# A change to a kernel

A Trainium2 kernel in raw Bass. Each change is traced through the code before it is run; then its result is given, and at the end why.

## The inputs

From the reference program:

~~~python
kernel_name = 'mk_early_fusion_d1_tok_img768_r4_623f56'
~~~

The reference program's inputs, by name, type and shape:

~~~text
x: float32 [32, 3, 112, 112]
txt: float32 [32, 32, 192]
L0_tok_pl_w: float32 [192, 3, 16, 16]
L0_tok_pl_b: float32 [192]
L0_tok_pl_dw: float32 [192, 1, 3, 3]
L0_tok_pl_pw: float32 [192, 192, 1, 1]
L0_tok_pl_pwb: float32 [192]
L0_tok_pg_w1: float32 [192, 768, 1, 1]
L0_tok_pg_b1: float32 [192]
L0_tok_pg_dw: float32 [192, 1, 3, 3]
L0_tok_pg_pw: float32 [192, 192, 1, 1]
L0_tok_pg_pwb: float32 [192]
L0_tok_pg_w2: float32 [192, 192, 1, 1]
L0_tok_pg_b2: float32 [192]
L0_tok_alpha: float32 [1, 192, 1, 1]
L0_tok_f1_dw: float32 [192, 1, 3, 3]
L0_tok_f1_pw: float32 [192, 192, 1, 1]
L0_tok_f1_pwb: float32 [192]
L0_tok_f2_dw: float32 [192, 1, 3, 3]
L0_tok_f2_pw: float32 [192, 192, 1, 1]
L0_tok_f2_pwb: float32 [192]
L0_tok_f3_dw: float32 [192, 1, 3, 3]
L0_tok_f3_pw: float32 [192, 192, 1, 1]
L0_tok_f3_pwb: float32 [192]
L0_tok_ln_g: float32 [192]
L0_tok_ln_b: float32 [192]
L0_tok_cls: float32 [1, 1, 192]
L0_attn_w_norm1: float32 [192]
L0_attn_W_in: float32 [384, 192]
L0_attn_W_gate: float32 [384, 192]
L0_attn_W_xproj: float32 [128, 384]
L0_attn_W_dt: float32 [384, 96]
L0_attn_b_dt: float32 [384]
L0_attn_A_log: float32 [384, 16]
L0_attn_D_skip: float32 [384]
L0_attn_W_out: float32 [192, 384]
L0_attn_w_ffn_norm: float32 [192]
L0_attn_W_up: float32 [512, 192]
L0_attn_W_gate_ffn: float32 [512, 192]
L0_attn_W_down: float32 [192, 512]
L0_ffn_ln1_g: float32 [192]
L0_ffn_ln1_b: float32 [192]
L0_ffn_in_proj_w: float32 [576, 192]
L0_ffn_in_proj_b: float32 [576]
L0_ffn_out_proj_w: float32 [192, 192]
L0_ffn_out_proj_b: float32 [192]
L0_ffn_ln2_g: float32 [192]
L0_ffn_ln2_b: float32 [192]
L0_ffn_router_w: float32 [8, 192]
L0_ffn_router_b: float32 [8]
L0_ffn_w1: float32 [8, 192, 768]
L0_ffn_b1: float32 [8, 768]
L0_ffn_w2: float32 [8, 768, 192]
L0_ffn_b2: float32 [8, 192]
~~~

## The kernel

This version passes the check below. Parts that the changes do not touch are left out, as marked.

~~~python
import itertools
from contextlib import ExitStack
import numpy as np
import concourse.bass as bass
from concourse import mybir
F32 = mybir.dt.float32
BF16 = mybir.dt.bfloat16
I32 = mybir.dt.int32
ALU = mybir.AluOpType
ACT = mybir.ActivationFunctionType
AX = mybir.AxisListType
B = 32
D = 192
# ... lines 14 to 17 left out
S = 1 + PATCHES + TXT
# ... lines 19 to 33 left out
def stack(base, *tensors):
    at = {}
    for name, size in tensors:
        at[name] = base
        base += -(-size // 32) * 32
    return at, base
# ... lines 40 to 66 left out
NP = IM * PATCHES
# ... lines 68 to 76 left out
PADN = CH * PADC + FRONT + 1
PRODUCTS = 14
def tokenizer(nc, ctx, at, ps, H, vec, ident, eye, xcol, w_pl, w_pg, had, pw_mix, w96, vecs, pwb_row, lng_row, lnb_row, cls_row, txt):
    if True:
        def sb(name, shape, dt=F32):
            return nc.alloc_sbuf_tensor_at(name, shape, dt, offset=at[name])
# ... lines 83 to 120 left out
        s_w2 = sem("a_w2"); s_tg = sem("a_tg"); s_h = sem("a_h")
# ... lines 122 to 144 left out
        def dw(eng, own, src, dst, tiles, c, col, done, given=None, read=None, tap=tap, parts=TAP_PARTS):
# ... lines 146 to 165 left out
            eng.sem_inc(done, 1)
# ... lines 167 to 173 left out
        def sync(sp, tail):
# ... lines 175 to 185 left out
            sp.wait_ge(s_h, CH)
# ... lines 187 to 298 left out
        def scalar(act, tail):
# ... lines 300 to 347 left out
            for w in range(WAVES):
                if w + 1 < CH:
                    gelu(w + 1)
                if 0 <= w - 1 < CH:
                    act.wait_ge(s_h, w)
# ... lines 353 to 363 left out
                if w < CH:
                    act.wait_ge(s_loc, w + 1)
                    if w > 0:
                        act.wait_ge(s_h, w)
# ... lines 368 to 407 left out
        def vector(v, tail):
# ... lines 409 to 440 left out
            def first_sums(c):
                v.wait_ge(s_h, c + 1)
# ... lines 443 to 475 left out
        def gpsimd(g, tail):
# ... lines 477 to 498 left out
            for w in range(WAVES):
# ... lines 500 to 504 left out
                if w < CH:
# ... lines 506 to 509 left out
                    i.then_inc(s_h, 1)
# ... lines 511 to 529 left out
N = G * S
ROUNDS = B // G
INNER = 384
NI = INNER // 128
STATE = 16
FFN = 512
NF = FFN // 128
EXPERTS = 8
TILES = B * S * 2 // 128 + EXPERTS - 1
RW = 208
CAP = -(-B * S // 128) * 128
BUCKET_ROWS = EXPERTS * CAP + 8 * 128
def at_least(eng, sem, value):
    if not isinstance(value, int) or value > 0:
# ... lines 544 to 546 left out
DFF = 768
KF = DFF // 128
W1_ROW = DFF + DFF // 2
U32 = mybir.dt.uint32
GROUPS = ((0, 8), (8, 28), (28, 32))
def attention_front(nc, ctx, at, ps, H, vec, ident, w_qk, w_v, w_ao, w_r, rows_c, cst):
    def sb(name, shape, dt=F32):
        return nc.alloc_sbuf_tensor_at(name, shape, dt, offset=at[name])
    def sem(name):
        return ctx.enter_context(nc.semaphore(name))
# ... lines 557 to 560 left out
    kB = sb("kB", [128, 2, 3, G, 4, S]); V = sb("V", [S, 2, G, HEADS, DH + 1]); XS = sb("XS", [S, 2, G, RW]); inc = sb("c_inc", [S, EXPERTS, G + 1])
# ... lines 562 to 603 left out
    def project(pe, name, m_, done):
        for k in range(2):
            mm = pe.matmul(ps[:, BANKS[name], 0:N], wqk[:, k, m_, :], x2T[:, k, :], start=k == 0, stop=k == 1)
        mm.then_inc(done, 1)
# ... lines 608 to 651 left out
def mamba(nc, ctx, block, at, ps, tok, fr, H, vec, ident, w_zg, w_x, w_dt, a_log, w_o, w_ug, w_dn, onehot, b_d, xs):
    if True:
        def sb(name, shape, dt=F32):
            return nc.alloc_sbuf_tensor_at(name, shape, dt, offset=at[name])
        def sem(name):
            return ctx.enter_context(nc.semaphore(name))
# ... lines 658 to 661 left out
        A = sb("A", [128, NI, STATE])
        oh = sb("oh", [128, 2 * STATE]); sel = sb("sel", [128, STATE, 128], BF16)
        zero = sb("b_zero", [128, RW])
# ... lines 665 to 706 left out
        WIDE.update(N0=BANK_Y, N1=BANK_Y + 1)
        def is_last(p):
            return isinstance(p, int) and p == ROUNDS - 1
        def wide(name, p):
            return WIDE[name] if is_last(p) else bank(name)
        def program(engine, scan_first, step, pre, post, ending, side_first=False, done=(), late=lambda: None):
# ... lines 713 to 721 left out
            for s in range(STATE):
                if s not in done:
# ... lines 724 to 737 left out
        def _(sp):
# ... lines 739 to 747 left out
            for j in range(ROUNDS):
# ... lines 749 to 766 left out
                sp.dma_start(xs[j * part:(j + 1) * part, :].rearrange("(n p) c -> p n c", p=128),
                             zero[:].rearrange("p (a c) -> p a c", a=1).broadcast_to([128, part // 128, RW])).then_inc(s_zf, 16)
# ... lines 769 to 775 left out
        def _(pe):
            def free(name, mine, other):
                n = PLACE[name]
                side = SIDE_TILES[n][1]
                for back in range(1, len(SIDE_TILES) // SIDE + 1):
# ... lines 781 to 787 left out
                    if not isinstance(index, int) or index >= 0:
                        pe.wait_ge(s_free, index * per + at)
                    return
            def turn(src, names, done, mine, other):
                for k in range(2):
# ... lines 793 to 795 left out
                    mm.then_inc(done, 1)
            def pair(banks, w, x, m, done):
# ... lines 798 to 800 left out
                for k in range(2):
                    half = slice(64 * k, 64 * k + 64)
                    pe.matmul(ps[:, banks[k], 0:N], w[half, 2, c_], x[half, 1, :], start=False, stop=True).then_inc(done[k], 1)
# ... lines 804 to 830 left out
            def post(p, par, s, other):
# ... lines 832 to 846 left out
                if s in (10, 11, 12, 13):
# ... lines 848 to 852 left out
                    elif m >= 2:
# ... lines 854 to 878 left out
            def add_y(i, par, s):
# ... lines 880 to 882 left out
                if s == STATE - 1:
                    if isinstance(i, int) and i == 0:
# ... lines 885 to 891 left out
            def step(i, par, s, last):
                if not last or s + 2 < STATE:
                    spread_c(i, par, s + 2)
                add_y(i, par, s)
# ... lines 896 to 927 left out
            program(pe, first, step, pre, post, ending, side_first=True, done=EARLY, late=late)
        @block.scalar
        def _(act):
            def keep_turned(dst, names, v_, done, kept, j):
                high = slice(64, 128)
                act.wait_ge(done, j * 2 + 1)
                act.activation(dst[:, 0, :], ps[:, bank(names[0]), 0:N], ACT.Identity, bias=0.0, scale=vec[:, v_:v_ + 1]).then_inc(kept, 1)
                act.wait_ge(done, j * 2 + 2)
# ... lines 936 to 938 left out
            def rows_of(j, q):
                b = bass.ds(j * G + q, 1)
                return H[:, b, :].rearrange("p a c -> p (a c)"), b
            def softplus_in(j, m):
                if isinstance(j, int) and j == 0 and m == 0:
# ... lines 944 to 950 left out
            def pre(j, par, s, other):
                if s == 1:
                    if isinstance(j, int) and j == 0:
# ... lines 954 to 1037 left out
            def step(i, par, s, last):
                if s == 0 and (not isinstance(i, int) or i > 0):
                    drain(i - 1)
                if not last or s + 2 < STATE:
                    decays(i, par, s + 2)
                if s == 3 and isinstance(i, int) and i == 0:
                    act.wait_ge(s_bx, 1)
                    for m in range(NI):
                        a = act.activation(skip[:, m, :], ident[:], ACT.Copy, scale=vec[:, V_DSKIP + m:V_DSKIP + m + 1])
                    a.then_inc(s_skip, 1)
# ... lines 1048 to 1070 left out
            program(act, first, step, pre, post, ending, side_first=True, done=(1, 2, 3, 4), late=late)
        @block.vector
        def _(v):
# ... lines 1074 to 1090 left out
            def pre(j, par, s, other):
# ... lines 1092 to 1100 left out
                if s == 10 and isinstance(j, int) and j == 0:
# ... lines 1102 to 1113 left out
            def post(p, par, s, other):
# ... lines 1115 to 1127 left out
                if s in (14, 15):
# ... lines 1129 to 1132 left out
                    v.tensor_tensor(H[:, bass.ds(p * G + 2 * h, 2), :], x1[:, 2 * h:2 * h + 2, :],
# ... lines 1134 to 1146 left out
            def step(i, par, s, last):
                v.wait_ge(s_scan, 2 * (i * STATE + s) + 2)
                v.wait_ge(s_pc, i * STATE + (s + 1))
                v.tensor_tensor(hs[:, s % LONG], hs[:, s % LONG],
                                ps[:, BANK_C + s % 2, 0:N].rearrange("p (a n) -> p a n", a=1).broadcast_to([128, NI, N]),
                                ALU.mult).then_inc(s_hc, 1)
                if not last or s + 1 < STATE:
                    scan(i, s + 1)
# ... lines 1155 to 1202 left out
            program(v, first, step, pre, post, ending, done=(3, 4, 5, 6))
        @block.gpsimd
        def _(g):
# ... lines 1206 to 1212 left out
            def pre(j, par, s, other):
# ... lines 1214 to 1216 left out
                if s in (10, 11) and isinstance(j, int) and j == 0:
# ... lines 1218 to 1230 left out
            def post(p, par, s, other):
# ... lines 1232 to 1234 left out
                if s == 6:
                    g.wait_ge(s_hf, p + 1)
                    for k in range(2):
                        n = g.tensor_tensor(x1[:, 2 * k:2 * k + 2, :], x1[:, 2 * k:2 * k + 2, :],
                                            H[:, bass.ds(p * G + 2 * k, 2), :], ALU.add)
# ... lines 1240 to 1256 left out
            def step(i, par, s, last):
                if s == 10 and not last:
                    g.wait_ge(s_u, i + 2)
                if not last or s + AHEAD < STATE:
                    inputs(i, par, s + AHEAD)
            def tail(point):
                chunk_roots(0)
            g.memset(nh[:], -0.5).then_inc(s_nh, 1)
            g.wait_ge(s_nh, 1)
            tok.gpsimd(g, tail)
            for c in range(1, CH):
                chunk_roots(c)
            g.memset(zero[:], 0.0).then_inc(s_zero, 1)
            def ending(last):
                g.wait_ge(s_bx, ROUNDS * STATE)
                fr.fills(g)
                fr.roots(g, 0)
                post(last, 1, 4, None)
                post(last, 1, 6, None)
                fr.roots(g, 1)
                fr.roots(g, 2)
            program(g, first, step, pre, post, ending)
        left = Stage()
        left.s_H, left.s_add = s_H, s_add
# ... lines 1281 to 1286 stand in the diff
    if True:
        def sb(name, shape, dt=F32):
            return nc.alloc_sbuf_tensor_at(name, shape, dt, offset=at[name])
        def sem(name):
            return ctx.enter_context(nc.semaphore(name))
        mv, r1, r12, nh, wqk, wv, wao, wr, bro, cs = fr.mv, fr.r1, fr.r12, fr.nh, fr.wqk, fr.wv, fr.wao, fr.wr, fr.bro, fr.cs
        kB, V, XS, inc, turned, x2, x2T, qT = fr.kB, fr.V, fr.XS, fr.inc, fr.turned, fr.x2, fr.x2T, fr.qT
        s_w, s_cst, s_x2, s_tr, s_x2T, s_q, s_k, s_qT, s_kT, s_v, s_V, s_r1 = (
            fr.s_w, fr.s_cst, fr.s_x2, fr.s_tr, fr.s_x2T, fr.s_q, fr.s_k, fr.s_qT, fr.s_kT, fr.s_v, fr.s_V, fr.s_r1)
        Mx = sb("Mx", [S, EXPERTS, G + 1])
        tri, ones, iota_e, first_row, keep, token, iota_t = (
            cs[:, a_:b_] for a_, b_ in itertools.pairwise(itertools.accumulate(
                (0, S, S, EXPERTS, EXPERTS, EXPERTS * (G + 1), B, TILES + 1))))
        x = sb("c_x", [S, 2, D]); XN = sb("XN", [S, 2, G, D]); xnT = turned[:, 0:2 * N].rearrange("p (k n) -> p k n", k=2)
        st = sb("c_st", [S, G, 6]); mg = sb("c_mg", [S, G, 2]); ms = sb("c_ms", [S, G]); rr = sb("c_rr", [S, G])
        W = [S, G, EXPERTS]
        L = sb("c_L", W); eq = sb("c_eq", W); tt = sb("c_t", W); l2 = sb("c_l2", W); sel = [sb(f"c_sel{k}", W) for k in range(2)]
# ... lines 1304 to 1308 left out
        le_rest = sb("c_le2", [1, TILES + 1 - FIRST, EXPERTS]); XS_more = [sb("XS3", [S, G, RW]), sb("XS2", [S, G, RW])]
# ... lines 1310 to 1312 left out
        s_e = sem("c_e"); s_s = sem("c_s"); s_mx = sem("c_mx"); s_E = sem("c_E"); s_P = sem("c_P"); s_pt = sem("c_pt"); s_PTa = sem("c_PTa")
# ... lines 1314 to 1318 left out
        s_pick = sem("c_pick"); s_rank = sem("c_rank"); s_place = sem("c_place"); s_table = sem("c_table"); s_tab = sem("c_tab"); s_H1 = sem("c_H1")
# ... lines 1320 to 1323 left out
        ex = experts(nc, ctx, at, ps, out, W1, W2, te, to, ident, vec, xs, s_s, s_tab, s_b2)
# ... lines 1325 to 1334 left out
        def is_round(r):
            return not isinstance(r, int) or 0 <= r < ROUNDS
# ... lines 1337 to 1343 left out
        def program(engine, step, front, norm=lambda p, par, q: None, route=lambda i, par, q: None):
# ... lines 1345 to 1354 left out
        def _(sp):
            sp.wait_ge(left.s_H, 2 * ROUNDS + 2)
            for e in range(EXPERTS):
                sp.dma_start(W1[:, e, :], w1d[:, e, :]).then_inc(s_e, 16)
                sp.dma_start(W2[:, :, e, :], w2d[:, :, e, :]).then_inc(s_e, 16)
# ... lines 1360 to 1366 left out
            sp.dma_start(ex.b2[:], b2d.rearrange("(a e) d -> a e d", a=1).broadcast_to([128, EXPERTS, D])).then_inc(s_b2, 16)
            sp.dma_start(ex.b1[:], b1d).then_inc(ex.s_b1, 16)
            t = ex.loads(sp)
            sp.wait_ge(s_tab, 1)
# ... lines 1371 to 1379 left out
            sp.wait_ge(s_tab, 2)
            for done in s_late:
                sp.wait_ge(done, 16 * 2 * G)
# ... lines 1383 to 1386 left out
        def _(pe):
# ... lines 1388 to 1399 left out
            def turn(src, names, done, i):
                for k in range(2):
# ... lines 1402 to 1405 left out
                    mm.then_inc(done, 1)
            def project(name, m_, done, j):
# ... lines 1408 to 1410 left out
                mm.then_inc(done, 1)
# ... lines 1412 to 1502 left out
            t = ex.tensor(pe)
# ... lines 1504 to 1508 left out
            pe.wait_ge(s_e, 32 * EXPERTS)
            pe.wait_ge(s_tab, 1)
            pe.wait_ge(s_E, ROUNDS * G)
            t.up(0, 0, t.expert(0))
            pe.wait_ge(ex.s_xT, 2)
            step(i, par, 1)
            route(i, par, 1)
            t.up(1, 1, t.expert(1))
# ... lines 1517 to 1532 left out
            pe.wait_ge(s_tab, 2)
            t.rest()
        @block.scalar
        def _(act):
# ... lines 1537 to 1544 left out
            def route(i, par, q):
# ... lines 1546 to 1551 left out
                if q == 2 and is_round(i - 2):
                    gate_exp(i - 2)
            def gate_exp(p):
                act.wait_ge(s_d, p + 1)
                act.activation(e2[:], d_[:], ACT.Exp).then_inc(s_e2, 1)
            def step(i, par, q):
                if behind(i, q, 3):
                    r, c = behind(i, q, 3)
                    act.wait_ge(s_at, r * G + (c + 1))
                    act.activation(aoT[:, c % 2].rearrange("p k s -> p (k s)"), ps[0:HD, HEAD_OUT + c % 2, 256:256 + 2 * S],
                                   ACT.Copy).then_inc(s_aoT, 1)
                if behind(i, q, 1):
                    r, c = behind(i, q, 1)
                    act.wait_ge(s_pt, r * G + (c + 1))
                    act.activation(flat(PT[:, c % 2, 0:6, :]), ps[0:S, FLIP, 0:6 * S], ACT.Copy).then_inc(s_PTa, 1)
                if behind(i, q, 0):
                    act.wait_ge(s_E, i * G + (q + 1))
                    act.activation(flat(E[:, q % 2]), flat(E[:, q % 2]), ACT.Exp).then_inc(s_P, 1)
            program(act, step, front, route=route)
            i, par = ROUNDS, ROUNDS % 2
            t = ex.scalar(act)
            t.affine(0, 0)
            t.affine(1, 1)
            step(i, par, 0)
            t.lift(0, 0)
            route(i, par, 0)
# ... lines 1578 to 1588 stand in the diff
            for j in range(4, FIRST):
                t.step(j, j % 4)
            t.rest()
        @block.vector
        def _(v):
            def rows_of(j, q):
                b = bass.ds(j * G + q, 1)
                return H[:, b, :].rearrange("p a c -> p (a c)"), mv[:, b, 0:1].rearrange("p a c -> p (a c)"), b
            def front(j, par, q):
                if q == 3:
                    fr.keep_values(v, j, par, bank)
            def step(i, par, q):
                if behind(i, q, 0):
                    v.wait_ge(s_s, i * G + (q + 1))
                    sc = ps[0:S, SCORES:SCORES + 2, 0:6 * S].rearrange("p a (h s) -> p a h s", h=6)
                    v.tensor_reduce(mx[:, q % 2, :].rearrange("p (a h) -> p a h", a=2), sc, AX.X, ALU.max).then_inc(s_mx, 1)
                    v.wait_ge(s_mx, i * G + (q + 1))
# ... lines 1606 to 1625 left out
                if behind(i, q, 2):
                    r, c = behind(i, q, 2)
                    h_, m_, b = rows_of(r, c)
                    if isinstance(r, int) and r == 0 and c == 0:
# ... lines 1630 to 1656 left out
                if q == 2 and (not isinstance(i, int) or i + 2 < ROUNDS):
# ... lines 1658 to 1677 left out
            def normed(p, par):
# ... lines 1679 to 1681 left out
                elif is_round(p - 2):
# ... lines 1683 to 1686 left out
                v.tensor_copy(xs_[:, :, D + EXPERTS:D + EXPERTS + 1],
                              token[:, bass.ds(p * G, G)].rearrange("p (b a) -> p b a", a=1)).then_inc(s_xn, 1)
# ... lines 1689 to 1756 left out
            def which_experts(first, number, le):
# ... lines 1758 to 1761 left out
                own.did(v.tensor_scalar(te[:, first:first + number], tf[:, 0:number], float(EXPERTS - 1), None, ALU.min))
                do(v.tensor_tensor(le[:], le[:], hop[:].rearrange("p (a e) -> p a e", a=1).broadcast_to(TW), ALU.mult))
            def which_rows(first, number, le, starts):
# ... lines 1765 to 1769 left out
                v.sem_inc(s_tab, 1)
# ... lines 1771 to 1775 left out
                own.did(v.tensor_scalar(hop[:], fl[:], -128.0, float(CAP), ALU.mult, ALU.add))
                do(v.tensor_tensor(t1[:], fl[:], ct[:], ALU.subtract))
                do(v.tensor_scalar(t1[:], t1[:], float(FIRST), 0.0, ALU.add, ALU.max))
                do(v.tensor_tensor(t1[:], t1[:], fl[:], ALU.min))
            def other_tiles():
                v.wait_ge(s_nc, 2)
                do(v.tensor_scalar(ni[:], ni[:], 7, None, ALU.arith_shift_right))
                do(v.tensor_copy(nt[:], ni[:]))
                do(v.tensor_tensor(nt[:], nt[:], t1[:], ALU.subtract))
                do(v.tensor_tensor_scan(ct[:], ones[0:1, 0:EXPERTS], nt[:], 0.0, ALU.mult, ALU.add))
                do(v.memset(hop[:], 0.0))
                do(v.tensor_scalar(hop[:, 0:EXPERTS - 1], nt[:, 0:EXPERTS - 1], -128.0, float(CAP), ALU.mult, ALU.add))
                do(v.tensor_tensor(nt[:, 0:EXPERTS - 1], t1[:, 1:EXPERTS], t1[:, 0:EXPERTS - 1], ALU.subtract))
                do(v.scalar_tensor_tensor(hop[:, 0:EXPERTS - 1], nt[:, 0:EXPERTS - 1], 128.0, hop[:, 0:EXPERTS - 1], ALU.mult, ALU.add))
                do(v.tensor_scalar(fl[:], t1[:], 128.0, None, ALU.mult))
            program(v, step, front, norm)
# ... lines 1792 to 1800 stand in the diff
            step(i, par, 2)
            norm(ROUNDS - 1, 1 - par, 3)
            rank(ROUNDS - 2)
            t.step(0, 0)
            normed(ROUNDS - 1, 1 - par)
            hb = H[:, (ROUNDS - 1) * G:B, :]
            v.tensor_tensor(hb, hb, XN[:, 1 - par], ALU.add).then_inc(s_add, 1)
            t.step(1, 1)
            offsets(ROUNDS - 2)
            gates(ROUNDS - 2)
            place(ROUNDS - 2)
            t.step(2, 2)
            pick(ROUNDS - 1)
            rank(ROUNDS - 1)
            t.step(3, 3)
            offsets(ROUNDS - 1)
            gates(ROUNDS - 1)
            place(ROUNDS - 1)
            other_tiles()
            t.step(4, 0)
            which_experts(FIRST, TILES + 1 - FIRST, le_rest)
            t.step(5, 1)
            which_rows(FIRST, TILES + 1 - FIRST, le_rest, fl[:, 0:1])
            for j in range(6, FIRST):
                t.step(j, j % 4)
            t.rest()
        @block.gpsimd
        def _(g):
            g.wait_ge(s_w, 16 * 6)
            g.wait_ge(s_r1, 3)
            def scatter(p, c, ks=(0, 1)):
                for k in ks:
# ... lines 1833 to 1838 stand in the diff
                    g.tensor_tensor(x[:, c % 2, :], x[:, c % 2, :], bro[:, D:2 * D], ALU.add).then_inc(s_xb, 1)
                if q == 1 and is_round(i - 3):
                    g.wait_ge(s_slot, i - 3 + 1)
            def norm(p, par, q):
                if q == 3:
                    g.wait_ge(s_mg, p + 1)
                    g.tensor_tensor(rr[:], ms[:], nh[:, 0:G], ALU.pow).then_inc(s_rr, 1)
                    if p < ROUNDS - 1:
                        hb = H[:, bass.ds(p * G, G), :]
                        g.tensor_tensor(hb, hb, XN[:, par], ALU.add).then_inc(s_add, 1)
                    if p == ROUNDS - 3:
                        g.wait_ge(s_k, ROUNDS * 3)
                        g.memset(XS_more[0][:], 0.0).then_inc(s_pad, 1)
            def route(i, par, q):
# ... lines 1853 to 1861 stand in the diff
            step(i, par, 1)
            route(i, par, 1)
            norm(ROUNDS - 1, 1 - par, 3)
            route(i, par, 2)
            g.wait_ge(s_H0, 16 * FULL_ROUNDS)
            for n, p in enumerate((ROUNDS - 2, ROUNDS - 1)):
                t.add(3 * n)
                g.wait_ge(s_slot, p + 1)
                scatter(p, 0)
                scatter(p, 1, (0,))
                t.add(3 * n + 1)
                scatter(p, 1, (1,))
                scatter(p, 2)
                t.add(3 * n + 2)
                scatter(p, 3)
            for j in range(6, FIRST):
                t.add(j)
            g.wait_ge(s_H1, 16 * (ROUNDS - FULL_ROUNDS))
            for j in range(FIRST, TILES):
                t.add(j)
            t.done()
def experts(nc, ctx, at, ps, out, W1, W2, te, to, ident, vec, xs, s_s, s_tab, s_b2):
    if True:
        def sb(name, shape, dt=F32):
# ... lines 1886 to 1892 stand in the diff
        s_xg = [sem("e_xg0"), sem("e_xg1")]
        s_b1 = sem("e_b1s"); s_wh = sem("e_whs"); s_tx = sem("e_tx"); s_xT = sem("e_xT"); s_h = sem("e_h"); s_ge = sem("e_ge"); s_cp = sem("e_cp")
        s_ht = sem("e_ht"); s_hT = sem("e_hT"); s_y = sem("e_y"); s_yb = sem("e_yb"); s_yt = sem("e_yt"); s_add = sem("e_add")
        ex = Stage()
        ex.b1, ex.s_b1, ex.b2, ex.s_xT = b1, s_b1, b2, s_xT
        def turned(j):
            return {0: 7, 1: 6}.get(j, 2) if isinstance(j, int) else 2
        def rest_of(engine, step, first):
            for j in range(first, FIRST + 4):
                step(j, j % 4)
            with engine.Fori(FIRST // 4 + 1, TILES // 4 - 1) as i:
                for p in range(4):
                    step(i * 4 + p, p)
            for j in range(TILES - 4, TILES + 1):
                step(j, j % 4)
        def is_tile(j):
            return not isinstance(j, int) or 0 <= j < TILES
        def per_slot(j, p):
            return (j // 2 + 1) * 16 if isinstance(j, int) else (j - p) * 8 + 16
        def loads(sp):
            t = Stage()
            def load(j, p):
                row = sp.value_load(to[0:1, bass.ds(j, 1)] if not isinstance(j, int) else to[0:1, j:j + 1],
                                    min_val=0, max_val=BUCKET_ROWS - 128)
                sp.dma_start(xg[:, p, :], xs[bass.ds(row, 128), :]).then_inc(s_xg[p], 16)
# ... lines 1918 to 1921 left out
            def rest():
                for j in (FIRST, FIRST + 1):
                    again(j, j % 2)
                with sp.Fori(FIRST // 2 + 1, TILES // 2) as i:
                    for p in range(2):
                        again(i * 2 + p, p)
            t.load, t.again, t.rest = load, again, rest
            return t
        def tensor(pe):
            t = Stage()
            def expert(j):
                return pe.value_load(te[0:1, bass.ds(j, 1)] if not isinstance(j, int) else te[0:1, j:j + 1],
                                     min_val=0, max_val=EXPERTS - 1)
            def turn(j, p):
                pe.wait_ge(s_xg[p], per_slot(j, p))
                if not isinstance(j, int) or j >= 3:
                    at_least(pe, s_xT, j)
# ... lines 1939 to 1945 stand in the diff
                for h in range(2):
                    pe.matmul(ps[:, UP + h, 0:384], xT[:, p, 0, :],
# ... lines 1948 to 1954 stand in the diff
                pe.wait_ge(s_ge, j + 1)
                at_least(pe, s_hT, j)
                for k in range(KF):
                    mm = pe.transpose(ps[:, FLIPPED + k // 3, (k % 3) * 128:(k % 3 + 1) * 128], hb[:, p, k * 128:(k + 1) * 128], ident[:])
                mm.then_inc(s_ht, 1)
            def down(j, p, e, between):
                pe.wait_ge(s_hT, j + 1)
                at_least(pe, s_yb, j)
                for k in range(KF):
                    if k == 1:
                        between()
                    mm = pe.matmul(ps[:, Y, 0:D], hT[:, p, k, :], W2[:, k, bass.ds(e, 1), :].rearrange("p a n -> p (a n)"),
                                   start=k == 0, stop=k == KF - 1)
                mm.then_inc(s_y, 1)
            def step(j, p4):
                p = p4 % 2
# ... lines 1971 to 1977 stand in the diff
                    if is_tile(j + 2):
                        turn(j + 2, p)
                if is_tile(j - 1):
                    down(j - 1, 1 - p, e_down, next_turn)
                else:
                    next_turn()
            t.turn, t.up, t.flip, t.expert, t.step = turn, up, flip, expert, step
            t.rest = lambda: rest_of(pe, step, FIRST - 1)
            return t
        def scalar(act):
            t = Stage()
            def affine(j, p):
                act.wait_ge(s_tx, j + 1)
                high = slice(64, 128)
                act.activation(xT[:, p, 0, :], ps[:, turned(j), 0:128], ACT.Identity, bias=vec[:, V_E_B:V_E_B + 1], scale=vec[:, V_E_G:V_E_G + 1])
                for rows in (high, slice(0, 64)):
                    a = act.activation(xT[rows, p, 1, :], ps[high, turned(j), 128:256], ACT.Identity,
                                       bias=vec[high, V_E_B + 1:V_E_B + 2], scale=vec[high, V_E_G + 1:V_E_G + 2])
                a.then_inc(s_xT, 1)
            def expert(j):
                return act.value_load(te[0:1, bass.ds(j, 1)] if not isinstance(j, int) else te[0:1, j:j + 1],
                                      min_val=0, max_val=EXPERTS - 1)
            def lift(j, p):
                act.wait_ge(s_h, j + 1)
                act.activation(hb[:, p, :].rearrange("p (a n) -> p a n", a=2), ps[:, UP:UP + 2, 0:384], ACT.Copy).then_inc(s_ge, 1)
            def hidden(j, p):
                if isinstance(j, int) and j == 0:
                    act.wait_ge(s_b1, 16)
                    act.wait_ge(s_tab, 1)
                if isinstance(j, int) and j == FIRST:
                    act.wait_ge(s_tab, 2)
                e = expert(j)
                act.wait_ge(s_ht, j + 1)
                for k in range(KF):
                    a = act.activation(hT[:, p, k, :], ps[:, FLIPPED + k // 3, (k % 3) * 128:(k % 3 + 1) * 128], ACT.Gelu,
                                       bias=b1[:, k, bass.ds(e, 1)])
# ... lines 2014 to 2019 stand in the diff
            t.rest = lambda: rest_of(act, step, FIRST)
            return t
        def vector(v):
            t = Stage()
# ... lines 2024 to 2032 stand in the diff
            def affine(j, p):
                v.wait_ge(s_tx, j + 1)
                high = slice(64, 128)
                v.tensor_scalar(xT[:, p, 0, :], ps[:, turned(j), 0:128], vec[:, V_E_G:V_E_G + 1], vec[:, V_E_B:V_E_B + 1], ALU.mult, ALU.add)
                for rows in (high, slice(0, 64)):
                    a = v.tensor_scalar(xT[rows, p, 1, :], ps[high, turned(j), 128:256], vec[high, V_E_G + 1:V_E_G + 2],
                                        vec[high, V_E_B + 1:V_E_B + 2], ALU.mult, ALU.add)
                a.then_inc(s_xT, 1)
# ... lines 2041 to 2058 stand in the diff
                    v.wait_ge(s_y, j)
                    if isinstance(j, int) and j == 1:
                        v.wait_ge(s_b2, 16)
                    v.tensor_tensor(yb[:, 1 - p, :], ps[:, Y, 0:D], b2[:, bass.ds(e_out, 1), :].rearrange("p a n -> p (a n)"),
                                    ALU.add).then_inc(s_yb, 1)
                    if not isinstance(j, int) or j >= 5:
                        v.wait_ge(s_add, j * 16 - 64)
# ... lines 2066 to 2072 stand in the diff
            t = Stage()
            def add(j):
                p = j % 4
                g.wait_ge(s_yt, j + 1)
                if j > 0:
                    g.wait_ge(s_add, 16 * j)
                g.indirect_dma_start(out=out, out_offset=bass.IndirectOffsetOnAxis(ap=dest[:, p:p + 1], axis=0),
# ... lines 2080 to 2086 stand in the diff
def _halves(a):
    import numpy as np
    a = np.asarray(a).reshape(192, -1)
    out = np.zeros((128, 2 * a.shape[1]), a.dtype)
    out[0:96, 0:a.shape[1]] = a[0:96]
    out[0:96, a.shape[1]:] = a[96:192]
    return out
def _two_thirds(a):
    import numpy as np
    a = np.asarray(a).reshape(192)
    return np.stack([a[0:128], np.concatenate([a[128:192], a[128:192]])], axis=1)
def _paired(first, second):
    import numpy as np
    first, second = np.asarray(first).T, np.asarray(second).T
    return np.stack([first[0:128], second[0:128], np.concatenate([first[128:192], second[128:192]])], axis=1)
def _mixed(loc, g):
    import numpy as np
    loc, g = np.asarray(loc).reshape(192, -1), np.asarray(g).reshape(192, -1)
    return np.stack([loc[0:128], np.concatenate([loc[128:192], g[128:192]]), g[0:128]], axis=1)
# ... lines 2106 to 2121 left out
def _layout(x):
# ... lines 2123 to 2131 left out
    a["w96"] = np.stack([t[n].reshape(192, 192).T.reshape(2, 96, 192)
# ... lines 2133 to 2166 left out
    before = np.triu(np.ones((s, s), f32), 1)
# ... lines 2168 to 2174 left out
def places(base):
    F, NS = 4, 3 * N * 4
    shared, base = stack(-(-base // 32) * 32, ("vec", V_N * F), ("b_id", 128 * F), ("te", (TILES + 1) * F),
                         ("to", (TILES + 1) * F))
    pad, half = PADN * F, NP * 2 * F
    dense = 2 * IM * ROW * GRID * F
    early, over = stack(base, ("wp", 6 * D * F), ("hd", 2 * PIX * F), ("wc", KT * 2 * D * F), ("pwm", 3 * D * F), ("xc", 2 * KT * NP * F),
                        ("D1", 3 * NP * F), ("LS", half), ("G2", half), ("TG", half), ("PF0", 2 * pad), ("PF1", 2 * pad))
    late, end = stack(over, ("PF2", 2 * pad), ("L2", CH * half), ("R2", half), ("prod", PRODUCTS * NP * F), ("DF0", dense),
                      ("DF1", dense), ("DF2", dense), ("wf", 8 * D * F), ("rows", 3 * D * F), ("gate", 8 * F), ("st", IM * 6 * F),
                      ("mv", B * 2 * F), ("ve", B * F), ("rs", B * F), ("nh", B * F), ("P1", 3 * pad))
    first, top = stack(base, ("rl", NS), ("ax", NS), ("u", NS), ("lnw", NS), ("hn", G * D * F), ("hT", 2 * N * F), ("sg", 2 * N * F), ("skip", NI * 128 * F),
                       ("dtin", N * F), ("R", N * F), ("Bs", N * F), ("wzg", 4 * INNER * F), ("wx", NI * 128 * F + 544), ("wdt", INNER * F),
                       ("sel", STATE * 128 * 2), ("Bb", 2 * STATE * N * F))
    first["oh"] = first["rl"]
    first["diag"] = -(-first["dtin"] // 64) * 64
    assert early["xc"] <= first["diag"] and first["diag"] + 9 * HD * F <= first["wzg"] and first["wzg"] <= early["D1"]
    assert top <= late["L2"] and first["Bb"] < early["PF0"]
    scan, top = stack(top, ("Bx", 4 * NS))
    assert top <= late["L2"]
    more, top = stack(late["L2"], ("z", 2 * NS), ("P3", 2 * N * 2), ("Pm", N * 2), ("A", NI * STATE * F), ("wo", NI * D * F), ("wdn", NF * D * F))
    assert top <= late["prod"]
    rest, top = stack(late["prod"], ("dt", 2 * NS), ("dtz", 2 * NS), ("xl", 2 * G * D * F))
    assert top <= late["DF0"]
    states, top = stack(top, ("hs", 4 * NS))
    assert top <= late["rows"]
    post, top = stack(top, ("y", NS), ("x1", G * D * F), ("hf", G * D * F), ("hfT", 2 * N * F), ("th", 2 * N * F), ("av", NF * N * F),
                      ("wug", 4 * FFN * F), ("b_zero", RW * F), ("b_ss", G * F), ("b_ms", G * F), ("b_rr", G * F))
    assert top <= end
    stats, _ = stack(end, ("b_st", IM * 6 * F), ("b_mv", B * 2 * F), ("b_root", 2 * B * F), ("b_nb", 2 * B * F), ("b_negm", B * F),
                     ("b_nh", 2 * IM * F))
    small = G * F
    table = G * EXPERTS * F
    front, top = stack(base, ("wqk", 12 * 128 * F), ("wv", 2 * D * F), ("wao", 2 * D * F), ("wr", 2 * EXPERTS * F),
                       ("bro", (2 * D + EXPERTS) * F), ("c_cst", (2 * S + 2 * EXPERTS + EXPERTS * (G + 1) + B + TILES + 1) * F), ("qb", 3 * F),
                       ("c_turned", G * D * F), ("x2T", 2 * N * F), ("qT", 2 * NS), ("V", 2 * G * HEADS * (DH + 1) * F),
                       ("c_mv", 2 * B * F), ("c_root", 2 * B * F), ("c_stats", 6 * B * F), ("c_nh", 2 * B * F))
    assert top <= first["sel"]
    routing, top = stack(top, ("c_x", 2 * D * F), ("ao", 2 * D * F), ("aoT", 4 * S * F), ("XN", 2 * G * D * F),
                         *((name, table) for name in ("c_L", "c_eq", "c_t", "c_l2", "c_sel0", "c_sel1", "c_gt0", "c_gt1", "c_sl")),
                         *((name, small) for name in ("c_ms", "c_rr", "c_m0", "c_m1", "c_it", "c_d", "c_e2", "c_gs0", "c_gs1")),
                         ("c_st", G * 6 * F), ("c_mg", G * 2 * F), ("c_sf", 2 * G * F), ("c_slot", 4 * G * F), ("c_ni", EXPERTS * F),
                         ("c_nt", EXPERTS * F), ("c_ct", EXPERTS * F), ("c_hop", EXPERTS * F), ("c_tf", (TILES + 1) * F),
                         ("mx", 2 * HEADS * F), ("rc", 2 * HEADS * F), ("Mx", EXPERTS * (G + 1) * F))
    top = max(top, first["Bb"])
# ... lines 2220 to 2226 stand in the diff
    tiles2, top = stack(heads["kB"] + 12 * N * F, ("hb", 2 * DFF * F), ("hT_", 2 * KF * 128 * F), ("XS2", G * RW * F))
    assert top <= heads["XS"]
    table_, top = stack(front["wqk"], ("XS3", G * RW * F), ("c_le2", (TILES + 1 - FIRST) * EXPERTS * F))
    assert top <= front["wv"]
    table1, top = stack(front["c_stats"], ("c_le1", FIRST * EXPERTS * F), ("c_fl", EXPERTS * F), ("c_t1", EXPERTS * F))
    assert top <= front["c_nh"]
    at = {}
    for part in (shared, early, late, first, scan, more, rest, states, post, stats, front, routing, heads, heads2, w_experts, tiles, tiles2, table_, table1):
        at.update(part)
    return at
def program(nc, io):
    xs = nc.dram_tensor("buckets", (BUCKET_ROWS, RW), F32, kind="Internal").ap()
    b_d = nc.dram_tensor("b_rows", (2, STATE, N), F32, kind="Internal").ap()
    with nc.sbuf_tensor("H", [S, B, D], F32) as H:
        with ExitStack() as ctx, ExitStack() as tok_ctx:
            ps = ctx.enter_context(nc.psum_tensor("ps", [128, 8, BANK], F32))
            at = places(nc.sbuf_base)
# ... lines 2244 to 2252 left out
            W1 = nc.alloc_sbuf_tensor_at("W1", [128, EXPERTS, W1_ROW], F32, offset=at["W1"])
            W2 = nc.alloc_sbuf_tensor_at("W2", [128, KF, EXPERTS, D], F32, offset=at["W2"])
            te = nc.alloc_sbuf_tensor_at("te", [1, TILES + 1], I32, offset=at["te"])
            to = nc.alloc_sbuf_tensor_at("to", [1, TILES + 1], I32, offset=at["to"])
            attention(nc, ctx, block, at, ps, fr, left, H, io["out"], xs, W1, W2, te, to, ident, vec, io["w1d"], io["w2d"], io["b1d"], io["b2d"])
# ... lines 2258 to 2268 left out
~~~

## The check

Each version is built for the chip and then run in the instruction-level simulator with its race detector on. The run must end, and the outputs must be finite and agree with the reference within bounds. A version can fail by a data race, a semaphore race, a deadlock, NaN or inf, wrong values, a read of memory that it has not written, or a refusal by the build. The simulator fills memory that was never written with NaN and refuses most reads of bytes that still belong to an earlier tile.

## Change 1, to the kernel above

~~~diff
--- before.py
+++ after.py
@@ -1281,6 +1281,7 @@
         return left
 K_NORM, K_PICK, K_RANK, K_GATES, K_PLACE = 8, 7, 13, 6, 4
 FIRST = 12
+HANDED = 7
 FULL_ROUNDS = 4
 assert (FULL_ROUNDS * G * S * 2 - EXPERTS * 127) // 128 >= FIRST
 def attention(nc, ctx, block, at, ps, fr, left, H, out, xs, W1, W2, te, to, ident, vec, w1d, w2d, b1d, b2d):
@@ -1578,11 +1579,13 @@
             step(i, par, 1)
             step(i, par, 2)
             t.lift(1, 1)
+            gate_exp(ROUNDS - 2)
             t.affine(2, 0)
             t.hidden(0, 0)
-            gate_exp(ROUNDS - 2)
-            t.step(1, 1)
+            t.lift(2, 0)
+            t.affine(3, 1)
             route(i + 1, 1 - par, 0)
+            t.hidden(1, 1)
             t.step(2, 2)
             t.step(3, 3)
             gate_exp(ROUNDS - 1)
@@ -1792,9 +1795,6 @@
             i, par = ROUNDS, ROUNDS % 2
             t = ex.vector(v)
             step(i, par, 0)
-            v.wait_ge(s_e, 32 * EXPERTS)
-            t.high_rows(0, 0)
-            t.high_rows(1, 1)
             t.keep_tail(0, 0)
             t.keep_tail(1, 1)
             step(i, par, 1)
@@ -1833,6 +1833,11 @@
                     g.indirect_dma_start(out=xs, out_offset=bass.IndirectOffsetOnAxis(ap=slot[:, p % 2, k, c:c + 1], axis=0),
                                          in_=slots(p)[:, c, :], in_offset=None).then_inc(s_scat[p], 16)
             def step(i, par, q):
+                if i == ROUNDS - 1 and q == 0:
+                    g.wait_ge(s_e, 32 * EXPERTS)
+                    g.wait_ge(s_tab, 1)
+                    for j in range(4):
+                        t.high_rows(j)
                 if behind(i, q, 2):
                     r, c = behind(i, q, 2)
                     g.wait_ge(s_x, r * G + (c + 1))
@@ -1853,9 +1858,9 @@
                 if q in (1, 2) and is_round(i - 3):
                     for c in range(2 * q - 2, 2 * q):
                         scatter(i - 3, c)
+            t = ex.gpsimd(g)
             program(g, step, lambda j, par, q: None, norm, route)
             i, par = ROUNDS, ROUNDS % 2
-            t = ex.gpsimd(g)
             g.wait_ge(s_s, ROUNDS * G)
             g.memset(XS_more[1][:], 0.0).then_inc(s_pad, 1)
             step(i, par, 0)
@@ -1886,7 +1891,7 @@
             return nc.alloc_sbuf_tensor_at(name, shape, dt, offset=at[name])
         def sem(name):
             return ctx.enter_context(nc.semaphore(name))
-        xg = sb("xg", [128, 2, RW]); xT = sb("xT", [128, 2, 2, 128]); b1 = sb("e_b1", [128, KF, EXPERTS]); wh = sb("wh", [128, 2, DFF // 2]); hb = sb("hb", [128, 2, DFF])
+        xg = sb("xg", [128, 2, RW]); xT = sb("xT", [128, 2, 2, 128]); b1 = sb("e_b1", [128, KF, EXPERTS]); wh = sb("wh", [128, 4, DFF // 2]); hb = sb("hb", [128, 2, DFF])
         hT = sb("hT_", [128, 2, KF, 128]); yb = sb("yb", [128, 2, D]); yt = sb("yt", [128, 4, D]); b2 = sb("b2", [128, EXPERTS, D])
         tail = sb("tail", [128, 4, EXPERTS + 1]); dest = sb("dest", [128, 4], U32)
         UP, FLIPPED, Y = 0, 3, 5
@@ -1939,7 +1944,8 @@
                 for k in range(2):
                     mm = pe.transpose(ps[:, turned(j), k * 128:(k + 1) * 128], xg[:, p, k * 64:k * 64 + 128], ident[:])
                 mm.then_inc(s_tx, 1)
-            def up(j, p, e):
+            def up(j, p4, e):
+                p = p4 % 2
                 pe.wait_ge(s_xT, j + 1)
                 pe.wait_ge(s_wh, j + 1)
                 at_least(pe, s_ge, j)
@@ -1948,7 +1954,7 @@
                               W1[:, bass.ds(e, 1), h * 384:(h + 1) * 384].rearrange("p a n -> p (a n)"), start=True, stop=False)
                 for h in range(2):
                     half = slice(64 * h, 64 * h + 64)
-                    w = wh[half, p, :] if h else W1[half, bass.ds(e, 1), DFF:W1_ROW].rearrange("p a n -> p (a n)")
+                    w = wh[half, p4, :] if h else W1[half, bass.ds(e, 1), DFF:W1_ROW].rearrange("p a n -> p (a n)")
                     mm = pe.matmul(ps[:, UP + h, 0:384], xT[half, p, 1, :], w, start=False, stop=True)
                 mm.then_inc(s_h, 1)
             def flip(j, p):
@@ -1971,7 +1977,7 @@
                 e_up = expert(j + 1) if is_tile(j + 1) else None
                 e_down = expert(j - 1) if is_tile(j - 1) else None
                 if is_tile(j + 1):
-                    up(j + 1, 1 - p, e_up)
+                    up(j + 1, (p4 + 1) % 4, e_up)
                 if is_tile(j):
                     flip(j, p)
                 def next_turn():
@@ -2014,6 +2020,10 @@
                 a.then_inc(s_hT, 1)
             def step(j, p4):
                 p = p4 % 2
+                if isinstance(j, int) and j + 1 < HANDED:
+                    lift(j + 1, 1 - p)
+                if isinstance(j, int) and j + 2 <= HANDED:
+                    affine(j + 2, p)
                 if is_tile(j):
                     hidden(j, p)
             t.affine, t.lift, t.hidden, t.step = affine, lift, hidden, step
@@ -2024,9 +2034,10 @@
             def expert(j):
                 return v.value_load(te[0:1, bass.ds(j, 1)] if not isinstance(j, int) else te[0:1, j:j + 1],
                                     min_val=0, max_val=EXPERTS - 1)
-            def high_rows(j, p):
+            def high_rows(j, p4):
                 e = expert(j)
-                v.tensor_copy(wh[64:128, p, :], W1[64:128, bass.ds(e, 1), DFF:W1_ROW].rearrange("p a n -> p (a n)")).then_inc(s_wh, 1)
+                v.wait_ge(s_h, j - 3)
+                v.tensor_copy(wh[64:128, p4, :], W1[64:128, bass.ds(e, 1), DFF:W1_ROW].rearrange("p a n -> p (a n)")).then_inc(s_wh, 1)
             def keep_tail(j, p4):
                 v.wait_ge(s_xg[p4 % 2], per_slot(j, p4 % 2))
                 v.tensor_copy(tail[:, p4, :], xg[:, p4 % 2, D:D + EXPERTS + 1]).then_inc(s_cp, 1)
@@ -2041,18 +2052,16 @@
             def step(j, p4):
                 p = p4 % 2
                 e_out = expert(j - 1) if is_tile(j - 1) else None
-                if isinstance(j, int) and j == 0:
-                    v.wait_ge(s_h, 1)
-                elif is_tile(j + 1):
+                if is_tile(j + 1) and not (isinstance(j, int) and j + 1 < HANDED):
                     v.wait_ge(s_h, j + 2)
                     v.tensor_copy(hb[:, 1 - p, :].rearrange("p (a n) -> p a n", a=2), ps[:, UP:UP + 2, 0:384]).then_inc(s_ge, 1)
-                if is_tile(j + 2):
-                    high_rows(j + 2, p)
+                if is_tile(j + 3) and not (isinstance(j, int) and j == 0):
+                    high_rows(j + 3, (p4 + 3) % 4)
                 if is_tile(j + 2):
                     if not isinstance(j, int) or j >= 2:
                         v.wait_ge(s_yt, j - 1)
                     keep_tail(j + 2, (p4 + 2) % 4)
-                    if not isinstance(j, int) or j > 0:
+                    if not isinstance(j, int) or j + 2 > HANDED:
                         affine(j + 2, p)
                 if is_tile(j - 1):
                     n = (p4 + 3) % 4
@@ -2066,7 +2075,7 @@
                     v.tensor_tensor(dest[:, n:n + 1], tail[:, n, EXPERTS:EXPERTS + 1], vec[:, V_ROW:V_ROW + 1], ALU.max)
                     v.wait_ge(s_yb, j)
                     v.tensor_scalar(yt[:, n, :], yb[:, 1 - p, :], tail[:, n, bass.ds(e_out, 1)], None, ALU.mult).then_inc(s_yt, 1)
-            t.high_rows, t.keep_tail, t.step = high_rows, keep_tail, step
+            t.keep_tail, t.step = keep_tail, step
             t.rest = lambda: rest_of(v, step, FIRST)
             return t
         def gpsimd(g):
@@ -2080,7 +2089,10 @@
                                      in_=yt[:, p, :], in_offset=None, compute_op=ALU.add).then_inc(s_add, 16)
             def done():
                 g.wait_ge(s_add, 16 * TILES)
-            t.add, t.done = add, done
+            def high_rows(j):
+                e = g.value_load(te[0:1, j:j + 1], min_val=0, max_val=EXPERTS - 1)
+                g.tensor_copy(wh[:, j, :], W1[:, bass.ds(e, 1), DFF:W1_ROW].rearrange("p a n -> p (a n)")).then_inc(s_wh, 1)
+            t.add, t.done, t.high_rows = add, done, high_rows
             return t
         ex.loads, ex.tensor, ex.scalar, ex.vector, ex.gpsimd = loads, tensor, scalar, vector, gpsimd
         return ex
@@ -2220,7 +2232,7 @@
     heads, top = stack(top, ("c_inc", EXPERTS * (G + 1) * F), ("kB", 24 * N * F), ("XS", 2 * G * RW * F))
     assert top <= scan["Bx"]
     heads2, top = stack(top, ("E", 2 * HEADS * S * F), ("PT", 2 * HEADS * S * F))
-    w_experts, end = stack(top, ("W1", EXPERTS * W1_ROW * F), ("wh", DFF * F), ("W2", KF * EXPERTS * D * F))
+    w_experts, end = stack(top, ("W1", EXPERTS * W1_ROW * F), ("wh", 2 * DFF * F), ("W2", KF * EXPERTS * D * F))
     tiles, top = stack(heads["kB"], ("xg", 2 * RW * F), ("xT", 4 * 128 * F), ("e_b1", KF * EXPERTS * F), ("yb", 2 * D * F), ("yt", 4 * D * F), ("b2", EXPERTS * D * F),
                        ("tail", 4 * (EXPERTS + 1) * F), ("dest", 4 * F))
     assert top <= heads["kB"] + 12 * N * F
~~~

### Trace

1. Hunks in order.
- `HANDED = 7` is added.
- Scalar tail: `gate_exp(ROUNDS - 2)` moves ahead of `t.affine(2, 0)`. `t.lift(2, 0)` and `t.affine(3, 1)` come in, and `t.hidden(1, 1)` now follows `route(i + 1, ...)`.
- Vector tail: the `s_e` wait and `high_rows` 0 and 1 go.
- GpSimd `step`: at `i == ROUNDS - 1`, `q == 0` it waits `s_e` and `s_tab`, then makes four copies into `wh`. `t = ex.gpsimd(g)` moves before `program`.
- `wh` becomes `[128, 4, 384]`, and `up` indexes it by `p4`.
- Scalar `step` gains lifts to tile 6 and affines to tile 7. Vector `step` loses those, and its `high_rows` runs three tiles ahead with wait `s_h >= j - 3`.
- GpSimd `high_rows` is new. The `wh` space is 2*DFF*F.

2. Sizes. `wh` needs 4*384*4 = 6144 bytes and `2 * DFF * F` = 6144, so allocation and shape agree. W2 moves up by 3072.
The terms of S (PATCHES and TXT) and G are in omitted lines. G is 4 from the q values. The `FULL_ROUNDS` assert gives S >= 80, and the TILES//4 loops fit TILES = 48, so S is 82 or 83.
Estimate in bytes: H 24576, shared about 1200, front about 33700, routing about 12900, heads about 38300, E and PT about 15700, and W1, wh, W2 79872. The sum is about 206300, against about 208 KiB usable (the Trainium skill's SBUF page). It fits with about 6.6 KB over, though V_N and the base are unseen.

3. Is the GpSimd copy legal? Source and destination are both SBUF, fp32, 128 partitions and 384 elements. `te` is read through `value_load`, as on other engines. `t` is bound before `program` calls `step`. `s_scat[p]` indexes a Python list with `i - 3`, so `i` is a plain integer and the test `i == ROUNDS - 1` is true once.

4. Who writes what it reads? W1 is covered by `wait_ge(s_e, 32 * EXPERTS)`: 8 experts times two DMAs of 16 is 256, the full total. `te` for tiles 0 to 3 is covered by `s_tab >= 1`, incremented in `which_rows`. The `wh` bytes lie between W1 and W2. The loads start after `left.s_H`, so the mamba tensors there are finished.

5. Can the `s_tab` wait at round 7 block? The vector call that fills the first table is in omitted lines. GpSimd in round i waits `s_slot` for `i - 3 + 1` and scatters `i - 3`, so place(p) falls in round p + 3 and place(3) in round 6. The table uses rounds 0 to 3, so round 6 is likely. If it were late in round 7, vector would need `s_xb` from the blocked GpSimd. This stays open as a risk.

6. Slot reuse in `wh`. Vector `step(1,1)` calls `high_rows(4, 0)` and waits `s_h >= 1`, so up(0), the last reader of slot 0, is complete. up(0) itself waited `s_wh >= 1`, so the GpSimd write is ordered too. Middle: step(16) writes tile 19 in slot 3 with `s_h >= 16`, so up(15) is done. Last: step(44) writes tile 47 in slot 3 with `s_h >= 44`, so up(43) is done. PE reads `(p4 + 1) % 4`: tile 12 from step(11, 3) is slot 0. This matches.

7. `s_wh` now has two incrementing engines. Could vector's fifth increment land before GpSimd's four? `s_h >= 1` alone would allow it. Before `t.step(1, 1)`, however, vector runs `norm(ROUNDS - 1, ...)` and `normed(ROUNDS - 1, ...)`, whose variance root is the GpSimd `rr` with `s_rr`, queued after the four copies. The GpSimd queue is strict FIFO per the PSUM page. The vector wait on `s_rr` is in an omitted line, but `rr` is computed nowhere else.

8. Handover of `s_ge` and `hb`. Scalar lifts tiles 0 to 6: explicit 0, 1, 2, then steps 2 to 5 give 3 to 6. Vector step(6) waits `s_h >= 8`. up(7) waited `s_ge >= 7`, so lift(6) precedes vector's increment. `hb` slot 1 was last read by flip(5), issued before up(7), and matmuls complete in order.

9. Handover of `s_xT`. Scalar affines run to tile 7 (step 5). Vector takes 8 at step(6) after `s_tx >= 9`. turn(8) waits `s_xT >= 8`, so affine(7) is done, and up(6) had finished with slot 0.

10. Does the scalar order deadlock?
- lift(2) needs up(2), in PE step(1), which needs affine(2) and `s_ge >= 2`; both come earlier.
- affine(3) needs turn(3), inside down(0), which needs only hidden(0).
- Old hidden(1) already needed flip(1) of the same PE step before `route`; if PE uses whole steps, nothing in that step needs hidden(1), and vector runs `normed(ROUNDS - 1, ...)` before `t.step(1, 1)`, so moving `route` likely adds no cycle.
- step(2): lift(3) needs up(3) with `s_xT >= 4` and `s_wh >= 4`. affine(4) needs turn(4) in down(1), with `s_hT >= 2` (hidden(1), done) and `s_yb >= 1` from vector step(1), which needs y(0).
- step(3): affine(5) needs turn(5), which sits in down(2), needing `s_yb >= 2` from vector step(2) and not gates(7). up(4) needs vector's `high_rows(4)`, from step(1).

11. `gate_exp(ROUNDS - 2)` now precedes hidden(0). Vector calls `gates(6)` after `t.step(1, 1)`, which waits `s_y >= 1`, hence hidden(0). If `s_d` were incremented in `gates`, this would be a cycle. The increment is omitted. In the loop scalar runs it at q == 2, and tail vector code never calls pick(6), so pick(6) is done by `step(i, par, 2)`. The difference of the two maxima fits there, before the exp that `gates` uses. The evidence favours no cycle without proving it.

12. PSUM. Scalar reads UP 0 and 1, bank 2, and FLIPPED 3 and 4 serially. Vector keeps Y, bank 5. PE rewrites the UP banks after `s_ge` and bank 2 after `s_xT`. No new pair of engines meets.

13. Weighing. The printed waits cover every reassigned buffer. The riskiest new access is the `wh` write by two engines, closed by `v.wait_ge(s_h, j - 3)` together with PE's `s_wh` wait and the `s_rr` order of step 7. A hang through `s_tab` at round 7 or through `s_d` is the main remaining doubt, and space comes after it. A pass is forecast.

Verdict before the run: it passes the check (chance of passing: 74 in 100).

### Result

The version passed the check. It also gave the right result on a Trainium2 chip.

## Why change 1 passed

A near version failed with a data race:

~~~text
RaceCondition: Serialization hazard (Pool instruction with Q7 core 4 reading SBUF partitions 64-79 then Pool instruction with Q7 core 0 reading SBUF partitions 64-79): the earlier instruction is Pool instruction #379 and engine Pool is only synchronized with Pool instructions through #372 when the current instruction issues; two Q7 cores both reading, or both writing, the same 16 SBUF partitions at the same time can corrupt data and hang the Pool engine (seen on trn2 hardware). Make the Pool engine wait for the earlier instruction's completion before it issues the current one.
Earlier instruction:
[cut]
~~~

From that version to this one:

~~~diff
--- before.py
+++ after.py
@@ -2092,5 +2092,5 @@
             def high_rows(j):
                 e = g.value_load(te[0:1, j:j + 1], min_val=0, max_val=EXPERTS - 1)
-                g.tensor_copy(wh[64:128, j, :], W1[64:128, bass.ds(e, 1), DFF:W1_ROW].rearrange("p a n -> p (a n)")).then_inc(s_wh, 1)
+                g.tensor_copy(wh[:, j, :], W1[:, bass.ds(e, 1), DFF:W1_ROW].rearrange("p a n -> p (a n)")).then_inc(s_wh, 1)
             t.add, t.done, t.high_rows = add, done, high_rows
             return t
~~~

The fragile place is the new Pool copy in `high_rows`. PE uses only the upper rows of `wh` (`w = wh[half, p4, :] if h`), so a copy of `[64:128]` would be enough for the values.

The near version made that copy. The settled rule is that Q7 cores are counted from the operand's start partition. A start at 64 therefore gives core 0 partitions 64-79. A Pool instruction that starts at 0 and reaches those rows gives them to core 4.

The message names this pair: core 4 reading 64-79 in #379, then core 0 reading 64-79, with Pool synchronized only through #372. The second instruction is a `high_rows` copy: core 0 on 64-79 means a start at 64, and that copy is the only line the repair changes. Core 4 on 64-79 means that the first started at partition 0; the cut text does not name it. The waits before the copies, `g.wait_ge(s_e, 32 * EXPERTS)` and `g.wait_ge(s_tab, 1)`, do not wait for Pool's own #379.

The line that holds is `g.tensor_copy(wh[:, j, :], W1[:, bass.ds(e, 1), DFF:W1_ROW]...`. It starts at 0, so core 4 keeps 64-79 in the copy as well. The rule is the settled one, and the hazard is stated by the message. The extra rows 0-63 of `wh` have no printed reader.

The trace in hindsight. The forecast was right, but step 3, the closest to the risk, checked of the copy's operands only memory, dtype and size. It never asked which Q7 core reads which partitions. Step 13 did name the `wh` write by two engines as the riskiest access, but weighed only its order against vector and PE, not against other Pool instructions. Its "The printed waits cover every reassigned buffer" also says too much: step 7 needed a vector wait on `s_rr` that is in a left-out line.
Step 10 is false in "needs only hidden(0)": `turn(3)` also waits on `s_xg` and on `s_xT >= 3`, and `flip(1)`, earlier on PE, waits `s_ge >= 2`. These do not close a cycle.
Step 2's "82 or 83" for S was a guess. Steps 5, 7 and 11 rested on left-out lines. The pass settles the hang doubts of steps 5 and 11 and the space doubt of step 2 for this build; the separate chip result was also right.

To carry over. When work moves onto Pool, compare the start partition of each operand with those of neighbouring Pool instructions. A copy that starts at a partition other than 0 shifts the Q7 core map and needs a wait or an explicit drain on Pool where an earlier Pool instruction from partition 0 that is not yet known complete reads, or writes, the same 16 SBUF partitions as it does; a copy from partition 0 keeps the same cores.
